# A change to a kernel

A Trainium2 kernel in raw Bass. Each change is traced through the code before it is run; then its result is given, and at the end why.

## The inputs

From the reference program:

~~~python
kernel_name = 'mk_sandwich_d1_jaxref_r8_62fee7'
~~~

The reference program's inputs, by name, type and shape:

~~~text
L0_attn_x: float32 [32, 256, 128]
L0_attn_Wq: float32 [128, 1024]
L0_attn_Wk: float32 [128, 1024]
L0_attn_Wv: float32 [128, 1024]
L0_attn_Wo: float32 [1024, 128]
L0_attn_Wf: float32 [128, 16]
L0_attn_bf: float32 [16]
L0_attn_Wg: float32 [128, 1024]
L0_attn_qnw: float32 [1024]
L0_attn_knw: float32 [1024]
L0_attn_onw: float32 [64]
L0_attn_kconv_w: float32 [1024, 4]
L0_attn_vconv_w: float32 [1024, 4]
L0_ffn_n1_w: float32 [128]
L0_ffn_n2_w: float32 [128]
L0_ffn_wq: float32 [128, 128]
L0_ffn_wk: float32 [128, 128]
L0_ffn_wv: float32 [128, 128]
L0_ffn_wo: float32 [128, 128]
L0_ffn_qn_w: float32 [8]
L0_ffn_kn_w: float32 [8]
L0_ffn_gate_w: float32 [4, 128]
L0_ffn_e0_up: float32 [256, 128]
L0_ffn_e0_down: float32 [128, 256]
L0_ffn_e1_w1: float32 [256, 128]
L0_ffn_e1_w2: float32 [256, 128]
L0_ffn_e1_down: float32 [128, 256]
L0_ffn_e2_l1: float32 [256, 128]
L0_ffn_e2_l2: float32 [256, 256]
L0_ffn_e2_l3: float32 [256, 256]
L0_ffn_e2_l4: float32 [128, 256]
L0_ffn_e3_down: float32 [128, 128]
L0_ffn_e3_up: float32 [256, 128]
L0_ffn_e3_out: float32 [128, 256]
~~~

## The kernel

This version passes the check below. Parts that the changes do not touch are left out, as marked.

~~~python
from contextlib import ExitStack
import numpy as np
import concourse.bass as bass
from concourse import mybir
F32 = mybir.dt.float32
F16 = mybir.dt.float16
I32 = mybir.dt.int32
BF16 = mybir.dt.bfloat16
ALU = mybir.AluOpType
ACT = mybir.ActivationFunctionType
X = mybir.AxisListType.X
P = 128
D = 128
T = 256
TT = T // P
H, DH = 16, 64
C = H * DH
# ... lines 18 to 20 left out
SLOT = 32
NE = 4
HID = 256
MUTE = 32
PAIRS = H // 2
HALF = 512
# ... lines 27 to 36 left out
WORK = ([("A", "k00"), ("A", "k01"), ("A", "k10"), ("A", "k11"), ("B", "kpT"), ("B", "qpT")]
        + [("A", n) for n in ("kT0", "qT0", "kT1", "qT1", "kT2", "qT2", "kT3", "qT3")]
        + [("B", "oB0"), ("B", "oB1"), ("B", "aT"), ("E", "down0"), ("E", "down1"), ("B", "wo0"), ("B", "wo1"),
# ... lines 40 to 46 stand in the diff
BLOCKS_AHEAD = {"X": 2, "A": 1, "B": 0, "E": -1}
class Segment:
    def __init__(self, n, offset):
        self.n, self.offset = n, offset
    def of(self, signal, n):
        return self.offset[signal.block] * signal.per + n
    def at(self, block, signal, n):
        return self.offset[block] * signal.per + n
class Signal:
    def __init__(self, sem, block, per):
        self.sem, self.block, self.per = sem, block, per
class Ring:
    def __init__(self, size, uses, segments):
        self.size, self.at, n = size, {}, 0
        self.names = [name for _, name in uses]
        for seg in segments:
# ... lines 63 to 69 left out
def build(nc, x_in, w, out):
    NB = x_in.shape[0]
    periods = range(-BLOCKS_AHEAD["X"], NB - BLOCKS_AHEAD["E"])
    segments = [Segment(n, {block: i + ahead for block, ahead in BLOCKS_AHEAD.items() if 0 <= i + ahead < NB})
                for n, i in enumerate(periods)]
    with ExitStack() as ctx:
# ... lines 76 to 81 left out
        def signal(name, block, per):
            return Signal(sem(name), block, per)
# ... lines 84 to 91 left out
        before = sb("before", [P, TT, NE, NE])
# ... lines 93 to 106 left out
        up0, up1, up2, l1 = (sb(n, [P, 2, HID], F16) for n in ("e0_upT", "e1_w1T", "e1_w2T", "e2_l1T"))
        l2, l3 = (sb(n, [P, 2, 2, HID], F16) for n in ("e2_l2T", "e2_l3T"))
        e3d = sb("e3_downT", [P, 2, D], F16)
        e3u = sb("e3_upT", [P, 2, HID], F16)
# ... lines 111 to 119 left out
        ks, qs, gs = tokens(region(0)), tokens(region(1)), tokens(region(2))
# ... lines 121 to 126 left out
        k_turned = pair(region(3))
        q_turned = [channels(o_sb[:].rearrange("p t h d -> p t (h d)")[:, a, 0:C].bitcast(F16)) for a in range(2)]
# ... lines 129 to 153 left out
        ss_qk, v_qk, a_qk, y_qk, r_qk = (sb(f"root_qk{i}", [P, 2, TT, H]) for i in range(5))
# ... lines 155 to 173 left out
        qTb = sb("qTb", [P, 4, 4, T], F16)
# ... lines 175 to 189 left out
        h0, h1 = (hid01[:, 2 * i * T:2 * (i + 1) * T].bitcast(F16).rearrange("p (a c t) -> p a c t", a=2, c=2)
                  for i in range(2))
        outT_b = region(2)[:, 0:1024].rearrange("p (g t) -> p g t", g=4)
        h2a, h2b, h3b = (sb(f"hid{i}", [P, 2, 2, T], F16) for i in range(3))
        h2c = h2a
        h3a = sb("h3a", [P, 2, 1, T], F16)
# ... lines 196 to 220 left out
        tanh_v = signal("tanh_v", "X", 4)
        q_squared = signal("q_squared", "A", 4)
        k_squared = signal("k_squared", "A", 4)
# ... lines 224 to 231 stand in the diff
        o_scale = signal("o_scale", "A", 2 + ROOT_STEPS)
        o_normed = signal("o_normed", "A", TT)
        y_ready = signal("y_ready", "A", TT)
# ... lines 235 to 247 left out
        h1_hi, h1_lo = signal("h1_hi", "B", 1), signal("h1_lo", "B", 1)
# ... lines 249 to 251 left out
        qk_summed = signal("qk_summed", "B", 1)
        b_scale = signal("b_scale", "B", 1 + ROOT_STEPS)
        qk_normed = signal("qk_normed", "B", 1)
# ... lines 255 to 261 stand in the diff
        x2_head = signal("x2_head", "B", 1)
        x2_squared = signal("x2_squared", "B", 1)
        x2_summed = signal("x2_summed", "B", 1)
# ... lines 265 to 289 left out
        work_freed = [sem(f"work_freed{i}") for i in range(4)] + scores_read
# ... lines 291 to 300 left out
        def used(seg, name):
            slot, before_it = place(seg, name)
            return work_freed[slot], before_it + 1
        def wait_used(eng, seg, names):
            latest = {}
            for name in names:
                latest[place(seg, name)[0]] = name
            for name in latest.values():
                eng.wait_ge(*used(seg, name))
# ... lines 310 to 312 left out
        def run(engine, *stages):
            for seg in segments:
                for block, stage in stages:
                    if block in seg.offset:
                        stage(seg)
# ... lines 318 to 327 left out
        at = [0]
# ... lines 329 to 343 left out
        at[0] = max(at[0], 2048)
# ... lines 345 to 368 left out
        def _(sp):
# ... lines 370 to 381 left out
            def load_residual(seg):
                b = batch(seg, "A")
                sp.wait_ge(x1_ready.sem, seg.at("A", x1_ready, 0))
# ... lines 385 to 398 left out
            def stack_unit(seg, name, turned, u, done, nat_of_hi, cross_of_hi, nat_of_lo, cross_of_lo):
# ... lines 400 to 402 left out
                for dst in nat_of_hi:
                    sp.dma_start(dst[lower, 0, cs], turned_hi[lower, cs]).then_inc(done[u].sem, 16)
                    sp.dma_start(dst[upper, 1, cs], turned_hi[upper, cs]).then_inc(done[u].sem, 16)
                for dst in cross_of_hi:
                    sp.dma_start(dst[upper, 0, cs], turned_hi[lower, cs]).then_inc(done[u].sem, 16)
                    sp.dma_start(dst[lower, 1, cs], turned_hi[upper, cs]).then_inc(done[u].sem, 16)
                sp.wait_ge(*used(seg, name))
                for dst in nat_of_lo:
                    sp.dma_start(dst[lower, 0, cs], turned_lo[lower, cs]).then_inc(done[u].sem, 16)
                    sp.dma_start(dst[upper, 1, cs], turned_lo[upper, cs]).then_inc(done[u].sem, 16)
                for dst in cross_of_lo:
                    sp.dma_start(dst[upper, 0, cs], turned_lo[lower, cs]).then_inc(done[u].sem, 16)
                    sp.dma_start(dst[lower, 1, cs], turned_lo[upper, cs]).then_inc(done[u].sem, 16)
            def stack_k(seg, u):
                stack_unit(seg, f"kT{u}", k_turned, u, k_stacked, (k1, k2), (), (), (k1,))
# ... lines 418 to 424 left out
            run(sp, ("X", load_x), ("A", load_residual), ("A", stack), ("E", store), ("X", move_cum))
            sp.wait_ge(out_stored.sem, 16 * NB)
# ... lines 427 to 433 stand in the diff
            def step(ins):
                steps[0] += 1
# ... lines 436 to 468 left out
            pool.memset(vs[:, :, :, DH], 1.0).then_inc(s_init, 1)
# ... lines 470 to 472 left out
            def rsqrt(seg, done, n, dst, src, name, tmp):
                cols = src.shape[-1]
                pool.tensor_tensor(tmp, src, eps[name][:, 0:cols], ALU.add).then_inc(done.sem, 1)
                pool.wait_ge(done.sem, seg.of(done, n))
                pool.tensor_tensor(dst, tmp, mhalf[:, 0:cols], ALU.pow).then_inc(done.sem, 1)
            def rstd_a(seg):
                pool.wait_ge(a_stats.sem, seg.of(a_stats, 4))
                rsqrt(seg, a_rstd, 1, rs_a[:], mv_a[:, :, 1], "ln", t_a[:])
            def square_k(t, half):
                def stage(seg):
                    lo = half * HALF
                    pool.wait_ge(*used(seg, f"k{t}{half}"))
                    pool.tensor_tensor(ksq[:, t, lo:lo + HALF], ks[:, t, lo:lo + HALF], ks[:, t, lo:lo + HALF],
                                       ALU.mult).then_inc(k_squared.sem, 1)
# ... lines 487 to 497 stand in the diff
                pool.tensor_tensor(osq.rearrange("p t (h d) -> p t h d", d=DH)[:, :, hh, :], num, num, ALU.mult)\
                    .then_inc(o_squared.sem, 1)
            def norm_o(seg):
                pool.wait_ge(o_scale.sem, seg.of(o_scale, o_scale.per))
                for t in range(TT):
                    pool.tensor_tensor(y[:, t].rearrange("p (h d) -> p h d", d=DH), o_sb[:, t, :, 0:DH],
                                       r_o[:, t].unsqueeze(2).broadcast_to([P, H, DH]), ALU.mult)\
# ... lines 505 to 521 left out
            def norm_b(seg):
                f = "p t a h d -> p (t a h) d"
                pool.wait_ge(q_weighted.sem, seg.of(q_weighted, 1))
                pool.wait_ge(b_scale.sem, seg.of(b_scale, b_scale.per))
                r = rr_b[:].rearrange("p t h -> p (t h)").unsqueeze(2).broadcast_to([P, TT * 2 * HB, DB])
                pool.tensor_tensor(qk[:].rearrange(f), qk[:].rearrange(f), r, ALU.mult).then_inc(qk_normed.sem, 1)
            def stack_unit(seg, name, turned, u, done, nat_of_hi, cross_of_hi, nat_of_lo, cross_of_lo):
# ... lines 529 to 531 left out
                for dst in nat_of_hi:
                    pool.dma_start(dst[lower, 0, cs], turned_hi[lower, cs]).then_inc(done[u].sem, 16)
                    pool.dma_start(dst[upper, 1, cs], turned_hi[upper, cs]).then_inc(done[u].sem, 16)
                for dst in cross_of_hi:
                    pool.dma_start(dst[upper, 0, cs], turned_hi[lower, cs]).then_inc(done[u].sem, 16)
                    pool.dma_start(dst[lower, 1, cs], turned_hi[upper, cs]).then_inc(done[u].sem, 16)
                pool.wait_ge(*used(seg, name))
                for dst in nat_of_lo:
                    pool.dma_start(dst[lower, 0, cs], turned_lo[lower, cs]).then_inc(done[u].sem, 16)
                    pool.dma_start(dst[upper, 1, cs], turned_lo[upper, cs]).then_inc(done[u].sem, 16)
                for dst in cross_of_lo:
                    pool.dma_start(dst[upper, 0, cs], turned_lo[lower, cs]).then_inc(done[u].sem, 16)
                    pool.dma_start(dst[lower, 1, cs], turned_lo[upper, cs]).then_inc(done[u].sem, 16)
            def stack_q(seg, u):
                stack_unit(seg, f"qT{u}", q_turned, u, q_stacked, (q2,), (q1,), (q1,), ())
# ... lines 547 to 552 left out
            def route(seg):
                pool.wait_ge(route_max.sem, seg.of(route_max, 2))
                pool.tensor_tensor(ls[:], lg[:], mx[:].unsqueeze(2).broadcast_to([P, TT, NE]),
                                   ALU.subtract).then_inc(route_shift.sem, 1)
            def rstd_f(seg):
                pool.wait_ge(f_stats.sem, seg.of(f_stats, 4))
# ... lines 559 to 565 stand in the diff
        @block.scalar
        def _(act):
            act.wait_ge(s_init, 1)
            def filled(seg, name):
                bank, slot, n = work_of(seg, name)
                act.wait_ge(work_filled[slot], n + 1)
                return bank, slot
            def project_q(name):
                def stage(seg):
                    t, lo = int(name[1]), int(name[2]) * HALF
                    bank, slot = filled(seg, name)
                    if name == "q00":
                        act.wait_ge(o_summed.sem, seg.of(o_summed, 0))
                    act.activation(qsq[:, t, lo:lo + HALF], bank[:], ACT.Square).then_inc(q_squared.sem, 1)
                    act.activation(qs[:, t, lo:lo + HALF], bank[:], ACT.Copy).then_inc(work_freed[slot], 1)
                return "A", stage
            def tanh_kg_of(name):
                def stage(seg):
                    n = KG_UNITS.index(name)
                    bank, slot = filled(seg, name)
                    if n >= 2:
                        act.wait_ge(*used(seg, KG_UNITS[n - 2]))
                    else:
                        act.wait_ge(*used(segments[seg.n - 1], V_UNITS[n + 2]))
                    act.activation(tanh_a[:, n % 2, :], bank[:], ACT.Tanh, scale=0.5).then_inc(tanh_kg.sem, 1)
                return "A", stage
            def tanh_of_v(seg, n):
                bank, _ = filled(seg, V_UNITS[n])
                if n >= 2:
                    act.wait_ge(*used(seg, V_UNITS[n - 2]))
                elif "A" in seg.offset:
                    act.wait_ge(*used(seg, KG_UNITS[n + 6]))
                act.activation(tanh_a[:, n % 2, :], bank[:], ACT.Tanh, scale=0.5).then_inc(tanh_v.sem, 1)
            def copy_xT(seg):
                bank, _ = filled(seg, "xT")
                act.activation(xh[:, TAPS - 1:], bank[:, 0:T], ACT.Copy).then_inc(xh_ready.sem, 1)
# ... lines 602 to 629 left out
                exps(seg, "A", steps)
            def copy_outT_b(seg, half):
                act.wait_ge(*multiplied(seg, f"B{4 * half + 3}"))
                act.activation(outT_b[:, 2 * half:2 * half + 2, :].rearrange("p g t -> p (g t)"), out_banks[half][:],
                               ACT.Copy).then_inc(outT_b_ready.sem, 1)
            def keep(seg):
                act.wait_ge(out_stored.sem, seg.at("B", out_stored, 0))
                act.wait_ge(x1_ready.sem, seg.at("B", x1_ready, 1))
                act.activation(x1_keep[:], x1[:], ACT.Copy).then_inc(x1_copied.sem, 1)
            def keep_head(seg):
                act.wait_ge(z_ready.sem, seg.of(z_ready, TT))
                act.wait_ge(f_norm.sem, seg.at("B", f_norm, 0))
                act.activation(x2[:, :, 0:MUTE], z[:, :, 0:MUTE], ACT.Copy).then_inc(x2_head.sem, 1)
            def copy_hT(seg):
                bank, _ = filled(seg, "hT")
                act.activation(hT[:, 0], bank[:, 0:T], ACT.Copy).then_inc(hT_hi.sem, 1)
            def copy_qkv(t):
                def stage(seg):
                    bank, slot = filled(seg, f"qkv{t}")
                    if t == 0:
                        act.wait_ge(k_lo.sem, seg.of(k_lo, 0))
                        act.wait_ge(q_lo.sem, seg.of(q_lo, 0))
                    act.activation(qk[:, t].rearrange("p a h d -> p (a h d)"), bank[:, 0:2 * D], ACT.Copy)\
                       .then_inc(qk_copied.sem, 1)
                    act.activation(vb[:, t, :, 0:DB], bank[:, 2 * D:3 * D].rearrange("p (h d) -> p h d", d=DB),
                                   ACT.Copy).then_inc(work_freed[slot], 1)
                return "B", stage
            def fetch_exp(seg):
# ... lines 658 to 660 left out
            def turned_pads(seg, name):
                bank, slot = filled(seg, name)
                return bank[:].bitcast(F16).rearrange("p (j t) -> p j t", j=4), slot
            def copy_first_k(seg):
                kturned, _ = turned_pads(seg, "kpT")
                act.activation(kTb[:, 0], kturned[:, 0], ACT.Copy).then_inc(k_spread.sem, 1)
            def copy_first_q(seg):
                qturned, _ = turned_pads(seg, "qpT")
                for r in range(4):
                    rows = slice(r * SLOT, (r + 1) * SLOT)
                    act.activation(qTb[rows, 0, r, :], qturned[rows, 0], ACT.Copy).then_inc(q_spread.sem, 1)
            def copy_other_pads(seg):
                kturned, kslot = turned_pads(seg, "kpT")
# ... lines 674 to 685 stand in the diff
            def copy_xfT(seg):
                bank, _ = filled(seg, "xfT")
                act.activation(xfT[:, 0], bank[:, 0:T], ACT.Copy).then_inc(xfT_hi.sem, 1)
# ... lines 689 to 695 stand in the diff
                if n >= 2:
                    act.wait_ge(hid_lo.sem, seg.of(hid_lo, LO_PARTS.index(gelus[n - 2]) + 1))
                act.activation(gelu32[n % 2][:, 0:cols], bank[:, 0:cols], ACT.Gelu).then_inc(hid_hi.sem, 1)
                act.activation(dst[:, 0].rearrange("p c t -> p (c t)"), bank[:, 0:cols], ACT.Gelu)\
                   .then_inc(work_freed[slot], 1)
            def tanh_e1(seg):
                bank, slot = filled(seg, "e1a")
                act.wait_ge(qk_summed.sem, seg.of(qk_summed, 1))
                act.activation(tanh_b[:], bank[:], ACT.Tanh, scale=0.5).then_inc(tanh_b_ready.sem, 1)
            def hi_e1(seg):
                act.wait_ge(*used(seg, "e1b"))
                act.activation(h1[:, 0].rearrange("p c t -> p (c t)"), tanh_b[:], ACT.Copy).then_inc(h1_hi.sem, 1)
            def turned_y(seg):
                for n, name in enumerate(("yTa", "yTb")):
                    slot = score_ring.place(seg, name)[0]
                    filled(seg, name)
                    act.activation(yT[0][:, 4 * n:4 * n + 4, :].rearrange("p c t -> p (c t)"),
                                   score_banks[slot][:].rearrange("p i t -> p (i t)"), ACT.Copy).then_inc(hi_a.sem, 1)
            def v_unit(n):
                return "X", lambda s: tanh_of_v(s, n)
            def gelu_of(name, dst):
                return "E", lambda s: gelu(s, name, dst)
            def turn(name, dst, *units):
                return "A", lambda s: turned(s, name, dst, units)
            def attend_b(*pairs):
                return "B", lambda s: exps(s, "B", pairs)
# ... lines 722 to 732 stand in the diff
                attend_a(4), tanh_kg_of("g10"), tanh_kg_of("g11"), attend_a(5), ("X", copy_xT), attend_a(6),
                ("X", gate), ("B", copy_xfT), attend_a(7), ("B", tanh_e1), ("B", route), ("B", hi_e1), ("B", keep),
                v_unit(0), v_unit(1), v_unit(2), v_unit(3), ("A", turned_y), ("B", fetch_gelu))
        @block.vector
        def _(dve):
# ... lines 738 to 763 left out
            for n, (srcs, scale, dst) in enumerate(groups):
                cols = sum(-(-r // P) * c if r >= P else r for _, r, c, _ in srcs)
# ... lines 766 to 777 left out
            def filled(seg, name):
                bank, slot, n = work_of(seg, name)
                dve.wait_ge(work_filled[slot], n + 1)
                return bank, slot
# ... lines 782 to 802 left out
            def stats_x(seg):
# ... lines 804 to 826 left out
            def gates_log(seg):
# ... lines 828 to 845 left out
            def take_cum(seg):
# ... lines 847 to 851 left out
            def split_cum(seg):
                dve.wait_ge(*used(seg, "cum"))
# ... lines 854 to 864 left out
            def silu(seg, name, th, th_ready, dst):
# ... lines 866 to 870 left out
                dve.scalar_tensor_tensor(out=dst, in0=th, scalar=1.0, in1=src, op0=ALU.add, op1=ALU.mult)\
                   .then_inc(work_freed[slot], 1)
            def silu_kg(name):
                m, t, lo, n = name[0], int(name[1]), int(name[2]) * HALF, KG_UNITS.index(name)
                return "A", lambda s: silu(s, name, tanh_a[:, n % 2, :], (tanh_kg.sem, s.of(tanh_kg, n + 1)),
                                           {"k": ks, "g": gs}[m][:, t, lo:lo + HALF])
            def silu_v(n):
                def stage(seg):
                    t, half = divmod(n, 2)
                    if "A" in seg.offset:
                        dve.wait_ge(*multiplied(seg, f"A{PAIRS - 1}"))
                    silu(seg, V_UNITS[n], tanh_a[:, n % 2, :], (tanh_v.sem, seg.of(tanh_v, n + 1)),
                         vs[:, t, half * 8:half * 8 + 8, 0:DH])
                return "X", stage
            def sum_qk(seg, t, m):
                for half in range(2):
                    lo, hh = half * HALF, slice(half * 8, half * 8 + 8)
                    squared, src, at_row = {"k": (k_squared, ksq, 0), "q": (q_squared, qsq, 1)}[m]
                    dve.wait_ge(squared.sem, seg.of(squared, 2 * t + half + 1))
                    dve.tensor_reduce(ss_qk[:, at_row, t, hh], by_head(src[:, t, lo:lo + HALF]), X, ALU.add)\
                       .then_inc((k_summed, q_summed)[at_row].sem, 1)
            def root_qk(seg):
                for n, (summed, eps_of) in enumerate(((k_summed, 4 * DH * EPS_A), (q_summed, DH * EPS_A))):
                    dve.wait_ge(summed.sem, seg.of(summed, 4))
# ... lines 895 to 909 stand in the diff
                    dve.wait_ge(hi_a.sem, seg.of(hi_a, TURNED.index(f"{name}{u}") + 1))
                    if name != "qT":
                        hi, lo = (part[:, 2 * u:2 * u + 2, :].rearrange("p c t -> p (c t)") for part in dst)
                        dve.tensor_tensor(lo, bank[:], hi, ALU.subtract).then_inc(work_freed[slot], 1)
# ... lines 914 to 919 left out
                    last.then_inc(work_freed[slot], 1)
# ... lines 921 to 926 left out
            def sum_o(seg, part):
                hh = slice(2 * O_PARTS[part][0], 2 * O_PARTS[part][1])
                dve.wait_ge(o_squared.sem, seg.of(o_squared, part + 1))
                for_heads = osq.rearrange("p t (h d) -> p t h d", d=DH)[:, :, hh, :]
                dve.tensor_reduce(sso[:, :, hh], for_heads, X, ALU.add).then_inc(o_summed.sem, 1)
# ... lines 932 to 940 left out
            def gate_o(seg):
# ... lines 942 to 945 left out
            def stats_of_o(seg):
                bank, slot = filled(seg, "attn_out")
                stats(seg, o_stats, lambda t: bank[:, t * D:(t + 1) * D], stats_o, mv_o)
            def layernorm_o(seg):
# ... lines 950 to 958 left out
                dve.wait_ge(x_copied.sem, seg.at("B", x_copied, 16))
                dve.tensor_tensor(x1[:], x_keep[:], x1[:], ALU.add).then_inc(x1_ready.sem, 1)
            def stats_of_b(seg):
# ... lines 962 to 967 left out
            def layernorm_b(seg):
                dve.wait_ge(b_rstd.sem, seg.at("B", b_rstd, 1))
# ... lines 970 to 972 left out
            def first_norm(seg):
# ... lines 974 to 977 left out
            def split_hT(seg):
# ... lines 979 to 981 left out
            def root_b(seg):
# ... lines 983 to 989 left out
            def pads(seg):
# ... lines 991 to 1014 left out
                    dve.wait_ge(f_norm.sem, seg.at("B", f_norm, 0))
# ... lines 1016 to 1025 left out
            def split_xfT(seg):
                bank, slot = filled(seg, "xfT")
                dve.wait_ge(xfT_hi.sem, seg.of(xfT_hi, 1))
                dve.tensor_tensor(xfT[:, 1], bank[:, 0:T], xfT[:, 0], ALU.subtract).then_inc(work_freed[slot], 1)
            def route(seg):
                bank, slot = filled(seg, "route")
                big = float(np.finfo(np.float32).max)
                dve.tensor_scalar(lg[:], bank[:, 0:TT * NE].rearrange("p (t e) -> p t e", t=TT), -big, big,
                                  ALU.max, ALU.min).then_inc(work_freed[slot], 1)
                dve.wait_ge(work_freed[slot], work_of(seg, "route")[2] + 1)
                dve.tensor_reduce(mx[:], lg[:], X, ALU.max).then_inc(route_max.sem, 2)
            def route_weights(seg):
                dve.wait_ge(route_exp.sem, seg.at("E", route_exp, 1))
                dve.tensor_reduce(es[:], ex[:], X, ALU.add).then_inc(route_dve.sem, 1)
                dve.wait_ge(route_dve.sem, seg.at("E", route_dve, 1))
                dve.reciprocal(er[:], es[:]).then_inc(route_dve.sem, 1)
                dve.wait_ge(route_dve.sem, seg.at("E", route_dve, 2))
                dve.tensor_tensor(pr[:], ex[:], er[:].unsqueeze(2).broadcast_to([P, TT, NE]), ALU.mult)\
                   .then_inc(route_dve.sem, 1)
                dve.wait_ge(route_dve.sem, seg.at("E", route_dve, 3))
# ... lines 1046 to 1049 left out
                dve.wait_ge(route_cmp.sem, seg.at("E", route_cmp, 2))
                dve.tensor_tensor(ge[:], ge[:], before[:], ALU.mult).then_inc(route_cmp.sem, 1)
                dve.wait_ge(route_cmp.sem, seg.at("E", route_cmp, 3))
                dve.tensor_tensor(cnt[:], gt[:], ge[:], ALU.add).then_inc(route_cmp.sem, 1)
                dve.wait_ge(route_cmp.sem, seg.at("E", route_cmp, 4))
                dve.tensor_reduce(rank[:], cnt[:], X, ALU.add).then_inc(route_dve.sem, 1)
                dve.wait_ge(route_dve.sem, seg.at("E", route_dve, 4))
                dve.scalar_tensor_tensor(out=top[:], in0=rank[:], scalar=1.5, in1=pr[:], op0=ALU.is_lt,
                                         op1=ALU.mult).then_inc(route_sel.sem, 1)
                dve.wait_ge(route_sel.sem, seg.at("E", route_sel, 1))
                dve.tensor_reduce(tsum[:], top[:], X, ALU.add).then_inc(route_dve.sem, 1)
                dve.wait_ge(route_dve.sem, seg.at("E", route_dve, 5))
                dve.tensor_scalar(trec[:], tsum[:], 1e-8, None, ALU.add).then_inc(route_recip.sem, 1)
                dve.wait_ge(route_recip.sem, seg.at("E", route_recip, 1))
                dve.reciprocal(tsum[:], trec[:]).then_inc(route_recip.sem, 1)
                dve.wait_ge(route_recip.sem, seg.at("E", route_recip, 2))
                dve.tensor_tensor(wts[:], top[:], tsum[:].unsqueeze(2).broadcast_to([P, TT, NE]), ALU.mult)\
                   .then_inc(wts_ready.sem, 1)
            def lo_part(seg, dst, src, hi_ready):
                cols = dst.shape[2] * T
# ... lines 1070 to 1076 stand in the diff
                bank, slot = filled(seg, "e1a")
                dve.wait_ge(tanh_b_ready.sem, seg.of(tanh_b_ready, 1))
                dve.scalar_tensor_tensor(out=tanh_b[:], in0=tanh_b[:], scalar=1.0, in1=bank[:], op0=ALU.add,
                                         op1=ALU.mult).then_inc(work_freed[slot], 1)
                bank, slot = filled(seg, "e1b")
# ... lines 1082 to 1089 stand in the diff
                for n, name in enumerate(("yTa", "yTb")):
                    slot = score_ring.place(seg, name)[0]
                    dve.wait_ge(hi_a.sem, seg.of(hi_a, TURNED.index(name) + 1))
# ... lines 1093 to 1095 left out
            def mix(seg, experts):
                if experts[0] == 0:
                    dve.wait_ge(wts_ready.sem, seg.at("E", wts_ready, 1))
                banks = [(filled(seg, f"down{t}") if experts[0] == 0 else work_of(seg, f"down{t}"))
                         for t in range(TT)]
                for e in experts:
                    for t in range(TT):
# ... lines 1103 to 1106 left out
                        dve.scalar_tensor_tensor(out=acc, in0=bank[:, e * P:e * P + D - MUTE],
                                                 scalar=wts[:, t, e:e + 1], in1=acc, op0=ALU.mult,
                                                 op1=ALU.add)\
                           .then_inc(mixed.sem if e < NE - 1 else work_freed[slot], 1)
# ... lines 1111 to 1113 left out
            def finish(seg):
# ... lines 1115 to 1120 left out
                dve.wait_ge(x1_copied.sem, seg.at("E", x1_copied, 1))
                dve.tensor_tensor(x1_keep[:], ex_out[:], x1_keep[:], ALU.add).then_inc(out_ready.sem, 1)
            def turn(name, dst, *units):
# ... lines 1124 to 1145 stand in the diff
            pe.wait_ge(s_load, loads_total)
            pe.wait_ge(s_const, 1)
            for n, (srcs, _, _) in enumerate(groups):
# ... lines 1149 to 1151 left out
                for _, rows, cols, src in srcs:
                    for c in range(cols // P):
                        for r in range(-(-rows // P)):
                            m = min(P, rows)
# ... lines 1156 to 1161 left out
            def take(seg, name):
# ... lines 1163 to 1167 left out
                pe.wait_ge(work_freed[slot], n)
                return bank, work_filled[slot]
            def turn(seg, name, src):
                bank, full = take(seg, name)
                for t in range(TT):
                    last = pe.transpose(bank[:, t * P:(t + 1) * P], src[:, t], ident[:])
                last.then_inc(full, 1)
# ... lines 1175 to 1187 left out
            def gate_logits(seg):
                bank, full = take(seg, "gate_logits")
                pe.wait_ge(xh_ready.sem, seg.of(xh_ready, 1))
                pe.wait_ge(*used(seg, "xT"))
# ... lines 1192 to 1213 left out
            def cumulate(seg):
                bank, full = take(seg, "cum")
                pe.wait_ge(gate_log.sem, seg.of(gate_log, gate_log.per))
                pe.matmul(bank[0:H, 0:T], fl[:, 0, :], tri[:], start=True, stop=False)
                pe.matmul(bank[0:H, P:T], fl[:, 1, :], tri[:, 0:P], start=False, stop=True).then_inc(full, 1)
            def turn_heads(seg, name, src, units):
                for u in units:
                    bank, full = take(seg, f"{name}{u}")
                    for i in range(2):
                        for t in range(TT):
                            c = 2 * u + i
                            last = pe.transpose(bank[:, i * T + t * P:i * T + (t + 1) * P],
# ... lines 1226 to 1235 stand in the diff
                slot, n = score_ring.place(seg, f"A{p}")
                pe.wait_ge(scores_read[slot], n)
                rows = (slice(0, DH + 6), slice(0, P))
                for i in range(2):
                    for cols, s, toks in BLOCKS:
                        dst = score_banks[slot][:, i, cols]
                        keys = slice(s * P, (s + 1) * P)
                        pe.matmul(dst, k1[:, i, p, keys], q1[:, i, p, toks], start=True, stop=False)
                        pe.matmul(dst, k2[rows[i], i, p, keys], q2[rows[i], i, p, toks], start=False, stop=False)
                        last = pe.matmul(score_banks[slot][:, i, cols.start:cols.start + P], identb[:], mask[:],
# ... lines 1246 to 1259 left out
            def attention_a(seg, steps):
                if steps[0] == 0:
                    pe.wait_ge(decay_loaded.sem, seg.at("A", decay_loaded, 64))
# ... lines 1263 to 1273 left out
            def turn_y(seg):
# ... lines 1275 to 1297 left out
            def qkv_b(t):
                def stage(seg):
                    bank, full = take(seg, f"qkv{t}")
                    pe.wait_ge(*used(seg, "hT"))
# ... lines 1302 to 1306 left out
            def turn_pads(seg):
# ... lines 1308 to 1317 left out
            def scores_b(seg, p):
# ... lines 1319 to 1322 left out
                two = qTb[:, j, r:r + 2, :]
                pe.matmul(first.rearrange("p (i t) -> p i t", i=2), kTb[:, j, 0:P], two, start=True, stop=False)
                pe.matmul(first.rearrange("p (i t) -> p i t", i=2)[:, :, 0:P], identb[:],
                          mask[:].unsqueeze(1).broadcast_to([P, 2, P]), start=False, stop=True)
                pe.matmul(second[:, 0:T].rearrange("p (i t) -> p i t", i=2), kTb[:, j, P:T], two[:, :, P:T],
                          start=True, stop=False)
                pe.matmul(second[:, 0:T].rearrange("p (i t) -> p i t", i=2), identb[:],
                          mask[:].unsqueeze(1).broadcast_to([P, 2, P]), start=False, stop=True)\
                  .then_inc(scores_ready[slot], 1)
# ... lines 1332 to 1339 stand in the diff
                for s in range(TT):
                    for i in range(2):
                        head = 2 * p + i
                        g, j = divmod(head, 4)
                        dst = out_banks[g // 2][j * SLOT:(j + 1) * SLOT, (g % 2) * T + s * P:(g % 2 + 1) * T]
# ... lines 1345 to 1355 left out
            def attention_b(seg, steps):
                for p in steps:
                    if p == 0:
                        pe.wait_ge(k_spread.sem, seg.of(k_spread, 1))
                        pe.wait_ge(q_spread.sem, seg.of(q_spread, 2))
                    if p == 1:
                        pe.wait_ge(q_spread.sem, seg.of(q_spread, 4))
                    if p == 2:
# ... lines 1364 to 1369 stand in the diff
                    if p >= 1:
                        values_b(seg, p - 1)
            def turn_out(seg):
                wait_used(pe, seg, ["oB0", "oB1"])
                turn(seg, "aT", ao[:].rearrange("p t h d -> p t (h d)"))
            def output_b(seg):
                for t in range(TT):
                    bank, full = take(seg, f"wo{t}")
                    pe.wait_ge(*used(seg, "aT"))
# ... lines 1379 to 1392 left out
            def wait_lo(seg, name):
                pe.wait_ge(hid_lo.sem, seg.of(hid_lo, LO_PARTS.index(name) + 1))
# ... lines 1395 to 1397 left out
            def route(seg):
                bank, full = take(seg, "route")
                pe.wait_ge(*used(seg, "xfT"))
# ... lines 1401 to 1405 left out
            def on_x(name, weights, cols=HID):
                return "E", lambda s: layer(s, name, flat_pair(weights), flat_pair(xfT), cols)
            def gate_of_x(name, weights):
                return "B", lambda s: layer(s, name, flat_pair(weights), flat_pair(xfT))
            def deeper(name, weights, before_it, inputs):
                def stage(seg):
                    wait_lo(seg, before_it)
                    layer(seg, name, tiled_pair(weights) if len(weights.shape) == 4 else flat_pair(weights),
                          tiled_pair(inputs))
                return "E", stage
            def experts_down(seg):
                steps = [(k, a, b) for k in range(2) for a, b in PARTS]
                for t in range(TT):
                    bank, full = take(seg, f"down{t}")
                    for e, name, hid in ((0, "e0", h0), (3, "e3b", h3b), (2, "e2c", h2c), (1, "e1", h1)):
                        if name == "e1":
                            pe.wait_ge(h1_lo.sem, seg.at("E", h1_lo, 1))
# ... lines 1423 to 1429 left out
            def k_unit(*units):
                return "A", lambda s: turn_k(s, units)
            def q_unit(*units):
                return "A", lambda s: turn_q(s, units)
            def attend_a(*steps):
                return "A", lambda s: attention_a(s, steps)
            def attend_b(*steps):
                return "B", lambda s: attention_b(s, steps)
            def project_a(*names):
                return "A", lambda s: project(s, names)
            def project_v(n):
                def stage(seg):
                    if "A" in seg.offset and V_UNITS[n] in spare.names:
                        pe.wait_ge(o_copied.sem, seg.of(o_copied, PAIRS))
                    project(seg, [V_UNITS[n]])
                return "X", stage
            def taps_of(name, first, end):
# ... lines 1447 to 1462 stand in the diff
def kernel(**inputs):
    import numpy as _np
# ... lines 1465 to 1480 left out
~~~

## The check

Each version is built for the chip and then run in the instruction-level simulator with its race detector on. The run must end, and the outputs must be finite and agree with the reference within bounds. A version can fail by a data race, a semaphore race, a deadlock, NaN or inf, wrong values, a read of memory that it has not written, or a refusal by the build. The simulator fills memory that was never written with NaN and refuses most reads of bytes that still belong to an earlier tile.

## Change 1, to the kernel above

~~~diff
--- before.py
+++ after.py
@@ -40,7 +40,7 @@
            ("A", "g00"), ("A", "g01"), ("A", "g10"), ("A", "g11"), ("X", "xT"), ("X", "gate_logits"), ("B", "xfT"),
            ("B", "route"), ("B", "e1a"), ("B", "e1b"), ("X", "v00"), ("X", "v01"), ("X", "cum")])
 SPARE = [("A", "q00"), ("B", "attn_out"), ("E", "e2a"), ("B", "hT"), ("A", "q01"), ("B", "qkv0"), ("B", "qkv1"),
-         ("E", "e3a"), ("A", "q10"), ("E", "e0"), ("A", "q11"), ("E", "e2b"), ("X", "v10"), ("X", "v11")]
+         ("E", "e3a"), ("E", "e2b"), ("A", "q10"), ("E", "e0"), ("A", "q11"), ("X", "v10"), ("X", "v11")]
 ATTENTION = [("B", f"B{p}") for p in range(PAIRS)] + [("A", f"A{p}") for p in range(PAIRS)]
 SCORES = [("E", "e3b"), ("E", "e2c")] + ATTENTION + [("A", "yTa"), ("A", "yTb")]
 TURNED = ["kT0", "qT0", "kT1", "qT1", "kT2", "qT2", "kT3", "qT3", "yTa", "yTb"]
@@ -224,8 +224,8 @@
         q_summed = signal("q_summed", "A", 4)
         k_summed = signal("k_summed", "A", 4)
         qk_scale = signal("qk_scale", "A", 2 + ROOT_STEPS)
-        k_normed = signal("k_normed", "A", 2)
-        q_normed = signal("q_normed", "A", 2)
+        k_normed = [signal(f"k_normed{i}", "A", 1) for i in range(2)]
+        q_normed = [signal(f"q_normed{i}", "A", 1) for i in range(2)]
         o_copied = signal("o_copied", "A", PAIRS)
         o_squared = signal("o_squared", "A", 3)
         o_summed = signal("o_summed", "A", 3)
@@ -255,7 +255,8 @@
         q_weighted = signal("q_weighted", "B", 1)
         k_hi, k_lo = signal("k_hi", "B", 2), signal("k_lo", "B", 1)
         q_hi, q_lo = signal("q_hi", "B", 2), signal("q_lo", "B", 1)
-        q_spread = signal("q_spread", "B", 7)
+        q_spread = signal("q_spread", "B", 6)
+        q_spread_dve = signal("q_spread_dve", "B", 1)
         k_spread = signal("k_spread", "B", 1)
         outT_b_ready = signal("outT_b_ready", "B", 2)
         den_ready = signal("den_ready", "B", TT)
@@ -427,7 +428,7 @@
         O_PARTS = [(0, 4), (4, 6), (6, 8)]
         KG_UNITS = ["k00", "k01", "k10", "k11", "g00", "g01", "g10", "g11"]
         V_UNITS = ["v00", "v01", "v10", "v11"]
-        LO_PARTS = ("e2a", "e3a", "e0", "e2b", "e3b", "e2c")
+        LO_PARTS = ("e2a", "e3a", "e2b", "e0", "e3b", "e2c")
         @block.gpsimd
         def _(pool):
             steps = [0]
@@ -487,11 +488,19 @@
                 return "A", stage
             def heads(ap):
                 return ap.rearrange("p t (h d) -> p (t h) d", d=DH)
+            def scale_others(seg):
+                wait_used(pool, seg, ["q10", "q11"])
+                pool.wait_ge(qk_scale.sem, seg.of(qk_scale, qk_scale.per))
+                hh = slice(8, 16)
+                for n, (x_t, done) in enumerate(((ks, k_normed), (qs, q_normed))):
+                    cols = x_t.rearrange("p t (h d) -> p t h d", d=DH)[:, :, hh, :]
+                    r = r_qk[:, n, :, hh].unsqueeze(3).broadcast_to([P, TT, H // 2, DH])
+                    pool.tensor_tensor(cols, cols, r, ALU.mult).then_inc(done[1].sem, 1)
             def square_o(seg, part):
                 first, end = O_PARTS[part]
                 hh = slice(2 * first, 2 * end)
                 if part == 0:
-                    pool.wait_ge(q_normed.sem, seg.of(q_normed, 2))
+                    pool.wait_ge(q_normed[1].sem, seg.of(q_normed[1], 1))
                     pool.wait_ge(*used(seg, "qT3"))
                 pool.wait_ge(o_copied.sem, seg.of(o_copied, end))
                 num = o_sb[:, :, hh, 0:DH]
@@ -559,7 +568,7 @@
                 rsqrt(seg, f_rstd, 1, rs_x[:], mv_f[:, :, 1], "ln", t_x[:])
             run(pool, square_k(0, 0), ("B", rstd_o), ("B", rstd_b), square_k(0, 1), square_k(1, 0), ("B", square_b),
                 ("B", weight_q), ("B", norm_b), square_k(1, 1),
-                ("X", rstd_a), ("A", lambda s: stack_q(s, 0)),
+                ("A", scale_others), ("X", rstd_a), ("A", lambda s: stack_q(s, 0)),
                 ("A", lambda s: stack_q(s, 1)), ("A", lambda s: stack_q(s, 2)), ("A", lambda s: stack_q(s, 3)),
                 ("E", rstd_f), ("B", square_x2), ("A", lambda s: square_o(s, 0)),
                 ("A", lambda s: square_o(s, 1)), ("B", route), ("A", lambda s: square_o(s, 2)), ("A", norm_o))
@@ -674,12 +683,9 @@
                 act.activation(kTb[:, 1:4].rearrange("p j t -> p (j t)"), kturned[:, 1:4].rearrange("p j t -> p (j t)"),
                                ACT.Copy).then_inc(work_freed[kslot], 1)
                 qturned, qslot = turned_pads(seg, "qpT")
-                for r in range(4):
+                for r in range(2):
                     rows = slice(r * SLOT, (r + 1) * SLOT)
-                    last = act.activation(qTb[rows, 1:4, r, :], qturned[rows, 1:4], ACT.Copy)
-                    if r < 3:
-                        last.then_inc(q_spread.sem, 1)
-                last.then_inc(work_freed[qslot], 1)
+                    act.activation(qTb[rows, 1:4, r, :], qturned[rows, 1:4], ACT.Copy).then_inc(q_spread.sem, 1)
             def copy_aT(seg):
                 bank, slot = filled(seg, "aT")
                 act.activation(aT[:], bank[:, 0:T], ACT.Copy).then_inc(work_freed[slot], 1)
@@ -689,7 +695,7 @@
             def route(seg):
                 act.wait_ge(route_shift.sem, seg.of(route_shift, 1))
                 act.activation(ex[:], ls[:], ACT.Exp).then_inc(route_exp.sem, 1)
-            gelus = ("e2a", "e3a", "e0", "e2b", "e3b", "e2c")
+            gelus = ("e2a", "e3a", "e2b", "e0", "e3b", "e2c")
             def gelu(seg, name, dst):
                 n, cols = gelus.index(name), dst.shape[2] * T
                 bank, slot = filled(seg, name)
@@ -722,11 +728,12 @@
             def attend_a(*steps):
                 return "A", lambda s: attention_a(s, steps)
             run(act, project_q("q00"), tanh_kg_of("k00"), tanh_kg_of("k01"), gelu_of("e2a", h2a), ("B", copy_hT),
-                tanh_kg_of("k10"), project_q("q01"), copy_qkv(0), copy_qkv(1), gelu_of("e3a", h3a), tanh_kg_of("k11"),
-                project_q("q10"), gelu_of("e0", h0), project_q("q11"), gelu_of("e2b", h2b), gelu_of("e3b", h3b),
-                ("B", copy_first_k), ("B", copy_first_q), gelu_of("e2c", h2c), ("B", fetch_exp),
-                attend_b(0, 1), ("B", copy_other_pads), attend_b(2), turn("kT", k_turned, 0), attend_b(3), turn("qT", q_turned, 0), attend_b(4),
-                turn("kT", k_turned, 1), attend_b(5), ("B", lambda s: copy_outT_b(s, 0)), turn("qT", q_turned, 1),
+                tanh_kg_of("k10"), project_q("q01"), copy_qkv(0), copy_qkv(1), gelu_of("e3a", h3a), gelu_of("e2b", h2b),
+                tanh_kg_of("k11"), project_q("q10"), gelu_of("e0", h0), project_q("q11"), gelu_of("e3b", h3b),
+                gelu_of("e2c", h2c), ("B", copy_first_k), ("B", copy_first_q), ("B", fetch_exp),
+                attend_b(0, 1), ("B", copy_other_pads), turn("kT", k_turned, 0), attend_b(2), turn("qT", q_turned, 0),
+                attend_b(3), turn("kT", k_turned, 1), attend_b(4), turn("qT", q_turned, 1), attend_b(5),
+                ("B", lambda s: copy_outT_b(s, 0)),
                 turn("kT", k_turned, 2), attend_b(6), turn("qT", q_turned, 2), turn("kT", k_turned, 3), attend_b(7),
                 turn("qT", q_turned, 3), ("B", lambda s: copy_outT_b(s, 1)),
                 attend_a(0, 1), ("B", copy_aT), attend_a(2, 3), ("B", keep_head), tanh_kg_of("g00"), tanh_kg_of("g01"),
@@ -895,15 +902,22 @@
                     dve.tensor_scalar(v_qk[:, n], ss_qk[:, n], eps_of, None, ALU.add).then_inc(qk_scale.sem, 1)
                 flat = [ap[:].rearrange("p a t h -> p (a t h)") for ap in (r_qk, v_qk, a_qk, y_qk)]
                 root(seg, qk_scale, 2, *flat)
+            def copy_other_q(seg):
+                bank, slot = filled(seg, "qpT")
+                qturned = bank[:].bitcast(F16).rearrange("p (j t) -> p j t", j=4)
+                for r, done in ((2, q_spread_dve.sem), (3, work_freed[slot])):
+                    rows = slice(r * SLOT, (r + 1) * SLOT)
+                    if r == 3:
+                        dve.wait_ge(q_spread.sem, seg.of(q_spread, 6))
+                    dve.tensor_copy(qTb[rows, 1:4, r, :], qturned[rows, 1:4]).then_inc(done, 1)
             def scale_qk(seg, half):
-                if half == 0:
-                    wait_used(dve, seg, ["q10", "q11"])
-                    dve.wait_ge(qk_scale.sem, seg.of(qk_scale, qk_scale.per))
+                wait_used(dve, seg, ["q10", "q11"])
+                dve.wait_ge(qk_scale.sem, seg.of(qk_scale, qk_scale.per))
                 hh = slice(half * 8, half * 8 + 8)
                 for n, (x_t, done) in enumerate(((ks, k_normed), (qs, q_normed))):
                     cols = x_t.rearrange("p t (h d) -> p t h d", d=DH)[:, :, hh, :]
                     r = r_qk[:, n, :, hh].unsqueeze(3).broadcast_to([P, TT, H // 2, DH])
-                    dve.tensor_tensor(cols, cols, r, ALU.mult).then_inc(done.sem, 1)
+                    dve.tensor_tensor(cols, cols, r, ALU.mult).then_inc(done[half].sem, 1)
             def split_turned(seg, name, dst, units):
                 for u in units:
                     bank, slot = filled(seg, f"{name}{u}")
@@ -1070,7 +1084,7 @@
                 dve.wait_ge(*hi_ready)
                 dve.tensor_tensor(dst[:, 1].rearrange("p c t -> p (c t)"), src[:, 0:cols],
                                   dst[:, 0].rearrange("p c t -> p (c t)"), ALU.subtract).then_inc(hid_lo.sem, 1)
-            gelus = ("e2a", "e3a", "e0", "e2b", "e3b", "e2c")
+            gelus = ("e2a", "e3a", "e2b", "e0", "e3b", "e2c")
             def gelu_lo(name, dst):
                 return "E", lambda s: lo_part(s, dst, gelu32[gelus.index(name) % 2], used(s, name))
             def swiglu(seg):
@@ -1082,8 +1096,8 @@
                 dve.wait_ge(*used(seg, "e1a"))
                 dve.tensor_tensor(tanh_b[:], tanh_b[:], bank[:], ALU.mult).then_inc(work_freed[slot], 1)
             def swiglu_lo(seg):
-                dve.wait_ge(*used(seg, "e1b"))
-                dve.wait_ge(h1_hi.sem, seg.of(h1_hi, 1))
+                dve.wait_ge(*used(segments[seg.n - 1], "e1b"))
+                dve.wait_ge(h1_hi.sem, seg.at("E", h1_hi, 1))
                 dve.tensor_tensor(h1[:, 1].rearrange("p c t -> p (c t)"), tanh_b[:],
                                   h1[:, 0].rearrange("p c t -> p (c t)"), ALU.subtract).then_inc(h1_lo.sem, 1)
             def split_y(seg):
@@ -1124,22 +1138,22 @@
                 return "A", lambda s: split_turned(s, name, dst, units)
             def copy(*pairs):
                 return "A", lambda s: copy_o(s, pairs)
-            run(dve, silu_kg("k00"), ("B", stats_of_o), ("B", layernorm_o), ("B", stats_of_b), silu_kg("k01"),
-                ("B", layernorm_b), gelu_lo("e2a", h2a), ("B", split_hT), silu_kg("k10"),
-                ("A", lambda s: sum_qk(s, 0, "k")), ("B", root_b), gelu_lo("e3a", h3a), silu_kg("k11"), ("B", pads),
-                gelu_lo("e0", h0), gelu_lo("e2b", h2b), ("A", lambda s: sum_qk(s, 0, "q")),
+            run(dve, silu_kg("k00"), ("E", swiglu_lo), ("B", stats_of_o), ("B", layernorm_o), ("B", stats_of_b),
+                ("B", layernorm_b), silu_kg("k01"), ("B", split_hT), silu_kg("k10"), gelu_lo("e2a", h2a),
+                ("A", lambda s: sum_qk(s, 0, "k")), ("B", root_b), gelu_lo("e3a", h3a), gelu_lo("e2b", h2b),
+                silu_kg("k11"), ("B", pads), gelu_lo("e0", h0), ("A", lambda s: sum_qk(s, 0, "q")),
                 ("A", lambda s: sum_qk(s, 1, "k")), ("A", lambda s: sum_qk(s, 1, "q")), ("A", root_qk),
-                ("A", lambda s: scale_qk(s, 0)), turn("kT", k_turned, 0), ("A", lambda s: scale_qk(s, 1)),
-                turn("qT", q_turned, 0), ("B", first_norm),
-                gelu_lo("e3b", h3b), turn("kT", k_turned, 1), turn("qT", q_turned, 1), ("X", stats_x),
-                gelu_lo("e2c", h2c), turn("kT", k_turned, 2), turn("qT", q_turned, 2),
+                ("A", lambda s: scale_qk(s, 0)), ("B", copy_other_q), ("X", stats_x), turn("kT", k_turned, 0),
+                turn("qT", q_turned, 0), ("B", first_norm), gelu_lo("e3b", h3b),
+                turn("kT", k_turned, 1), gelu_lo("e2c", h2c), turn("qT", q_turned, 1),
+                turn("kT", k_turned, 2), turn("qT", q_turned, 2),
                 ("X", layernorm_x), turn("kT", k_turned, 3), turn("qT", q_turned, 3), ("E", route_weights),
                 ("B", outputs_b), ("E", lambda s: mix(s, (0, 1, 2, 3))), copy(0),
                 ("E", stats_of_out), copy(1), ("E", finish), ("B", residual_b), silu_kg("g00"), silu_kg("g01"), copy(2),
                 ("B", normalize_b), silu_kg("g10"), silu_kg("g11"), copy(3), copy(4), ("X", split_xT), copy(5),
                 ("X", gates), ("B", split_xfT), ("A", lambda s: sum_o(s, 0)), copy(6), ("B", route), ("B", swiglu),
                 ("A", lambda s: sum_o(s, 1)), copy(7), ("A", lambda s: sum_o(s, 2)), ("A", root_o), silu_v(0),
-                silu_v(1), ("X", gates_log), ("A", gate_o), silu_v(2), silu_v(3), ("B", swiglu_lo), ("X", take_cum),
+                silu_v(1), ("A", gate_o), silu_v(2), ("X", gates_log), silu_v(3), ("X", take_cum),
                 ("A", split_y), ("X", split_cum))
         @block.tensor
         def _(pe):
@@ -1226,10 +1240,10 @@
                                                 src[:, t, c * P:(c + 1) * P], ident[:])
                     last.then_inc(full, 1)
             def turn_k(seg, units):
-                pe.wait_ge(k_normed.sem, seg.of(k_normed, units[-1] // 2 + 1))
+                pe.wait_ge(k_normed[units[-1] // 2].sem, seg.of(k_normed[units[-1] // 2], 1))
                 turn_heads(seg, "kT", ks, units)
             def turn_q(seg, units):
-                pe.wait_ge(q_normed.sem, seg.of(q_normed, units[-1] // 2 + 1))
+                pe.wait_ge(q_normed[units[-1] // 2].sem, seg.of(q_normed[units[-1] // 2], 1))
                 turn_heads(seg, "qT", qs, units)
             BLOCKS = ((slice(0, T), 0, slice(0, T)), (slice(T, T + P), 1, slice(P, T)))
             def scores_a(seg, p):
@@ -1332,8 +1346,8 @@
             def values_b(seg, p):
                 slot, n = score_ring.place(seg, f"B{p}")
                 if p == 0:
-                    wait_used(pe, seg, ["e0", "q11", "e2b"] if "E" in seg.offset and "A" in seg.offset
-                              else ["e0", "e2b"] if "E" in seg.offset else ["q10", "q11"])
+                    wait_used(pe, seg, ["e0", "q11"] if "E" in seg.offset and "A" in seg.offset
+                              else ["e2b", "e0"] if "E" in seg.offset else ["q10", "q11"])
                     pe.wait_ge(o_copied.sem, seg.at("B", o_copied, PAIRS))
                 pe.wait_ge(scores_read[slot], n + 1)
                 flat = probs[slot][:].rearrange("p i t -> p (i t)")
@@ -1364,6 +1378,7 @@
                         pe.wait_ge(*used(seg, "kpT"))
                         pe.wait_ge(q_spread.sem, seg.of(q_spread, 6))
                     if p == 3:
+                        pe.wait_ge(q_spread_dve.sem, seg.of(q_spread_dve, 1))
                         pe.wait_ge(*used(seg, "qpT"))
                     if p < PAIRS:
                         scores_b(seg, p)
@@ -1447,16 +1462,15 @@
                 return "A", lambda s: project_taps(s, name, first, end)
             run(pe, project_a("q00", "k00"), ("B", output_a), project_a("k01"), on_x("e2a", l1), project_a("k10"),
                 ("B", turn_h), project_a("q01"), taps_of("k11", 0, 1), qkv_b(0), qkv_b(1), on_x("e3a", e3d, P),
-                taps_of("k11", 1, 4), project_a("q10"), on_x("e0", up0), project_a("q11"),
-                deeper("e2b", l2, "e2a", h2a), deeper("e3b", e3u, "e3a", h3a), ("B", turn_pads),
-                deeper("e2c", l3, "e2b", h2b),
-                attend_b(0, 1, 2), k_unit(0), attend_b(3), q_unit(0), attend_b(4), k_unit(1), attend_b(5), q_unit(1),
+                deeper("e2b", l2, "e2a", h2a), taps_of("k11", 1, 4), project_a("q10"), on_x("e0", up0),
+                project_a("q11"), deeper("e3b", e3u, "e3a", h3a), deeper("e2c", l3, "e2b", h2b), ("B", turn_pads),
+                attend_b(0, 1), k_unit(0), attend_b(2), q_unit(0), attend_b(3), k_unit(1), attend_b(4), q_unit(1), attend_b(5),
                 k_unit(2), attend_b(6), q_unit(2), k_unit(3), attend_b(7), q_unit(3), attend_b(8),
                 attend_a(0), ("B", turn_values_b), attend_a(1), ("B", turn_out), ("E", experts_down), attend_a(2),
                 ("B", output_b), attend_a(3), project_a("g00", "g01"), attend_a(4), project_a("g10", "g11"),
                 attend_a(5), ("X", turn_x), attend_a(6), ("X", gate_logits), ("B", turn_xf), attend_a(7), ("B", route),
                 gate_of_x("e1a", up1), gate_of_x("e1b", up2), attend_a(8), project_v(0), project_v(1), project_v(2),
-                project_v(3), ("X", cumulate), ("A", turn_y))
+                project_v(3), ("A", turn_y), ("X", cumulate))
 _NAMES = ["x", "Wq", "Wk", "Wv", "Wo", "Wf", "bf", "Wg", "qnw", "knw", "onw", "kconv_w", "vconv_w"]
 _FFN = ["n1_w", "n2_w", "wq", "wk", "wv", "wo", "qn_w", "kn_w", "gate_w", "e0_up", "e0_down", "e1_w1", "e1_w2",
         "e1_down", "e2_l1", "e2_l2", "e2_l3", "e2_l4", "e3_down", "e3_up", "e3_out"]
~~~

### Trace

1. Hunks in order.
 - SPARE: "e2b" moves to just after "e3a".
 - `k_normed`, `q_normed` become pairs of one-count signals.
 - `q_spread` goes from 7 to 6 per batch; `q_spread_dve` is new.
 - LO_PARTS and both `gelus` tuples put e2b before e0.
 - Pool gains `scale_others` (ks, qs, r_qk, heads 8..15); `square_o` waits on `q_normed[1]`.
 - ACT `copy_other_pads` keeps r = 0, 1; the ACT list is reordered.
 - DVE gains `copy_other_q` (r = 2, 3 of qTb from the qpT bank); `scale_qk` waits unconditionally.
 - `swiglu_lo` moves from block B to block E of the next segment; the DVE list is reordered.
 - PE: `turn_k`/`turn_q` waits, `values_b` waits, a p == 3 wait, a new list.

2. Spare ring. PE now takes q00, attn_out, e2a, hT, q01, qkv0, qkv1, e3a, e2b, q10, e0, q11, v10, v11, which is the new SPARE order exactly. The size line is left out; the `values_b` waits fit two banks. With E and A present the last two uses before `values_b` are e0 and q11, as waited. With E but no A the sequence is attn_out, e2a, hT, qkv0, qkv1, e3a, e2b, e0, and the wait names e2b, e0. With A only, q10, q11. Each case names the last two uses.

3. Gelu order. ACT runs e2a, e3a, e2b, e0, e3b, e2c; DVE runs gelu_lo in the same order, so LO_PARTS counts 1..6 match. `gelu32[n % 2]`: e2b (n=2) waits count 1, e0 count 2, e3b count 3, e2c count 4. PE e2b needs lo of e2a, e3b needs count 2, e2c needs count 3. No operand is read ahead of its count.

4. Can the early e2b deadlock? PE e2b waits for DVE gelu_lo e2a, behind split_hT and silu k10. These need PE turn_h and k10, both before e2b on PE, and ACT copy_hT and tanh k10, both before gelu e2b on ACT. ACT then needs PE e2b before tanh k11, while PE finishes k11 only after e2b. The chain is acyclic. layernorm_b now precedes silu k01; it waits on Pool `rstd_b`, which stands before `square_k(0, 1)`, so Pool does not need k01 first.

5. Pool `scale_others`. It waits q10, q11 freed and the whole of `qk_scale`. `root_qk` on DVE follows all k silus and sums, so ks is written; ACT's earlier q copies precede q11 in its FIFO. DVE writes heads 0..7, Pool 8..15: disjoint. Operands are SBUF, four-dimensional like those of `square_o`, so no PSUM operand reaches Pool. Next-segment `root_qk` overwrites r_qk: DVE has by then split turned units that PE produced after `k_normed[1]` and `q_normed[1]`, both Pool increments. Ordered. Two engines incrementing one counter would have been ambiguous; the split into `done[half]` and `done[1]` gives each signal one producer.

6. Pool's place: square_k(1,1), scale_others, rstd_a, stack_q(0). rstd_a needs stats_x, which DVE now runs after copy_other_q. PE q_unit(0) does not need Pool's `scale_others` or anything after it, and no DVE step up to stats_x waits on stack_q in the printed lines.

7. qTb counts. copy_first_q gives 4, copy_other_pads gives 2: per = 6. PE p=1 waits 4; p=2 reads `qTb[:, 1, 0:2]` after 6; p=3 reads `qTb[:, 1, 2:4]` after `q_spread_dve` 1 and used qpT, which is the r=3 increment. Bytes covered. The slot is released only after `dve.wait_ge(q_spread.sem, seg.of(q_spread, 6))`, so ACT has finished reading the bank before qT0 takes it.

8. Does that wait cycle? q_spread 6 follows attend_b(0, 1) on ACT. Scores B0, B1 need e3b, e2c freed by ACT earlier; values_b(0) needs e0, q11. gelu e2c needs lo e0, before scale_qk on DVE. Neither needs DVE past copy_other_q. PE's k_unit(0) needs kpT freed by ACT, and q_unit(0) needs copy_other_q, which by then can finish. ACT order kT0, B2, qT0, B3, kT1, B4, qT1, B5 mirrors PE, and TURNED indices still rise in order.

9. PSUM collision on the qpT bank? copy_other_pads on ACT uses quadrants 0, 1; DVE uses 2, 3. But `copy_first_q` reads all four quadrants, and DVE's r=2 copy waits only for `filled(seg, "qpT")`. Nothing prints an order between DVE r=2 and ACT first_q r=2, on the same bank and quadrant. The Trainium skill's PSUM page says that two engines reading one bank and quadrant together collide on the chip. These are two reads of unchanged data, with no write between. The r=3 copy waits for count 6, so it is clear. This remains the one open exposure; it fails only if the check treats overlapping reads as a conflict and the two intervals meet.

10. `swiglu_lo` in E. `seg.at("E", h1_hi, 1)` is batch i-1; `used(segments[seg.n - 1], "e1b")` is that batch's B segment. Every E segment has a predecessor. experts_down waits `seg.at("E", h1_lo, 1)`; DVE meets swiglu_lo second in its list, long before. h1[:, 1]'s previous reader was last segment's experts_down, ordered by DVE's own mix.

11. tanh_b now lives into the next segment. tanh_e1 waits `qk_summed`, whose DVE sum follows swiglu_lo. That wait suggests tanh_b shares bytes with the squares from Pool `square_b`; the declaration is left out. Even so, square_b's input needs qkv, PE `qkv_b` waits `used(seg, "hT")`, and split_hT follows swiglu_lo on DVE. The old value is read first. h1[:, 0] is rewritten only by the later hi_e1.

12. Tail. PE turn_y before cumulate: turn_y needs gate_o, which DVE runs before gates_log and take_cum. gate_o needs norm_o on Pool, fed by root_o earlier. cumulate needs gates_log, before take_cum. split_y follows ACT turned_y, which does not wait on cum. No cycle. Score and work ring orders are unchanged: e3b, e2c, B0.. and kpT, qpT, kT0...

13. Weighing. Counts, ring orders and cross-engine cycles close. The riskiest new access is DVE's r=2 read of qpT beside ACT's copy_first_q: its data are safe by the `filled` wait, and the bank's release by the wait on 6, but the read pair itself is unordered. Second is tanh_b's longer life, closed by `pe.wait_ge(*used(seg, "hT"))`. The forecast is a pass, with a read-read bank conflict as the chief way to be wrong.

Verdict before the run: it passes the check (chance of passing: 69 in 100).

### Result

The version failed with a data race.

~~~text
PsumBankConflict: PSUM bank conflict (core 0): DVE READ(work1) and the earlier Activation READ(work1) both use PSUM bank 1, partitions 64-95, and nothing orders them: the earlier instruction is Activation instruction #71 and engine DVE is only synchronized with Activation instructions through #67.
Prior Instruction I-4627 : ACT Activation out=[dt.float16@qTb_set+262656:[[4096, 32], [1, 256]]] in=[dt.float16@work1_set+65536:[[1024, 32], [1, 256]], 0, 1, 0] func=ActivationFunctionType.Copy  update:S[q_spread]++1
Current Instruction I-11164 : DVE TensorCopy wait:S[work_filled1]>=16 out=[dt.float16@qTb_set+263680:[[4096, 32], [1024, 3], [1, 256]]] in=[dt.float16@work1_set+65792:[[1024, 32], [1, 768]]]  update:S[q_spread_dve]++1
~~~

## Trying a fix

Step 9 found it: DVE's r=2 copy in `copy_other_q` reads work1, bank 1, partitions 64-95, with nothing after Activation #71, the `copy_first_q` read, which increments `q_spread`; DVE knows only #67. It needs a wait for that read; count 4 covers the four first-column copies.

~~~diff
--- before.py
+++ after.py
@@ -906,4 +906,5 @@
                 bank, slot = filled(seg, "qpT")
                 qturned = bank[:].bitcast(F16).rearrange("p (j t) -> p j t", j=4)
+                dve.wait_ge(q_spread.sem, seg.of(q_spread, 4))
                 for r, done in ((2, q_spread_dve.sem), (3, work_freed[slot])):
                     rows = slice(r * SLOT, (r + 1) * SLOT)
~~~

Count 4 of this batch comes after every `copy_first_q` read; ACT's two remaining qpT reads are in quadrants 0 and 1, apart from r=2. No count changes. The new wait adds no cycle: count 4 comes from ACT's `copy_first_q`, which stands ahead of attend_b(0, 1) and needs nothing of this batch's `copy_other_q`. The risk is a second fault behind this one, in the lengthened life of `tanh_b`, in Pool's half of the scaling or in reuse of regions whose declarations are left out. Chance of passing: 77 in 100.

The patched version passed the check.

The run bears out that the r = 2 copy had to be ordered after ACT's read of the same quadrant, and that the added wait closes no cycle; the patched version was not run on a chip. It cures the fault. Count 3 already marks the ACT read of r = 2, so count 4 also waits for the r = 3 read, in another quadrant. DVE's r = 2 copy no longer overlaps `copy_first_q`. The change is otherwise kept; no run tested its hunks singly.

## Why change 1 failed

The deciding rule is in the Trainium skill's PSUM page: two engines on one bank and quadrant at once collide, ScalarE-read with VectorE-read included, even at disjoint columns. Before the change ACT alone read the qpT bank, so its own order kept these reads apart.

On a chip the reads do harm if they overlap in time: the page measures an error and mostly wrong data. Whether they overlap in this kernel was not measured.

The trace in hindsight. Step 9 found the exact pair and called it unordered, then discounted it: "These are two reads of unchanged data, with no write between." It made failure depend on whether "the two intervals meet". The PSUM page it cited counts reads against reads and says that colliding readers mostly get wrong data, and the message gives as its ground that nothing orders the two, without a word on intervals. The printed wait under `if r == 3`, beside four ACT reads behind the same fill, settled the case before the run.

Step 13 repeats the error: "its data are safe by the `filled` wait" covers PE's write only, not a collision between readers. Step 7's "so ACT has finished reading the bank" holds for the release after r = 3, not for the r = 2 copy. Step 9 rightly clears r = 3.

To carry over. When a PSUM bank's readers are split between ScalarE and VectorE, check every pair that shares a bank and 32-partition quadrant for a semaphore order between the two readers, even when both only read and their columns differ.
